# A change to a kernel

A Trainium2 kernel in raw Bass. Each change is traced through the code before it is run; then its result is given, and at the end why.

## The inputs

From the reference program:

~~~python
kernel_name = 'mk_adaln_ffn_d2_seqx_r8_81d26d'
~~~

The reference program's inputs, by name, type and shape:

~~~text
x: float32 [8, 128, 512]
itok_B_0_23: int32 [8]
itok_B_0_15: int32 [8]
L0_cond_W: float32 [512, 512]
L0_cond_b: float32 [512]
L0_cond_lora_As: float32 [32, 512, 16]
L0_cond_lora_Bs: float32 [32, 16, 512]
L0_ffn_A: float32 [4, 16, 512]
L0_ffn_B: float32 [4, 512, 16]
L0_ffn_Wr: float32 [4, 512]
L1_cond_weight: float32 [16, 512, 512]
L1_ffn_W_base: float32 [512, 512]
L1_ffn_b_base: float32 [512]
L1_ffn_W_gate: float32 [8, 512]
L1_ffn_A: float32 [8, 16, 512]
L1_ffn_B: float32 [8, 512, 16]
~~~

## The kernel

This version passes the check below. Parts that the changes do not touch are left out, as marked.

~~~python
import concourse.bass as bass
from concourse import mybir
from contextlib import ExitStack
def adaln_ffn_kernel(nc, xT_dram, xn_dram, head_dram, lora_dram, up0_dram, cond1_dram,
                     mix1_dram, up1_dram, bias1_dram, slots_dram, out_dram):
    fp32 = mybir.dt.float32
    fp32r = mybir.dt.float32r
    i32 = mybir.dt.int32
    ALU = mybir.AluOpType
    ACT = mybir.ActivationFunctionType
    AX = mybir.AxisListType
    P = 128
    NB, T, D = out_dram.shape
    K = D // P
    E0 = 4
    E1 = 8
    R = 16
    U0 = E0 * R
    Q0 = E0 + U0
    Q1 = E1 + E1 * R
    M1 = Q1 + D
    OA = D // 2
    CA = Q1 + OA
    CB = D - OA
    NP = NB // 2
    PLAIN = (0, 2)
    HALF = {0: 1, 2: 0}
    ROUND = [b for b in range(NB) if b not in PLAIN]
    NTH = {b: i for i, b in enumerate(ROUND)}
    NR = NB - 2
    WARM = 8
    LORA_SCALE = 2.0
    FFN0_SCALE = 4.0
    ctx = ExitStack()
    with ctx:
        def sb(name, shape, dt=fp32):
            return ctx.enter_context(nc.sbuf_tensor(name, shape, dt))
        def sem(name):
            return ctx.enter_context(nc.semaphore(name))
        xT = sb("xT", [P, NB, K, T])
        xn = sb("xn", [T, NB, D])
        C_BASE = K * Q0
        C_BIAS = C_BASE + K * D
        C_ID = C_BIAS + K
        C_TIE0 = C_ID + P
        C_TIE1 = C_TIE0 + E0 * E0
        C_MINE = C_TIE1 + E1 * E1
        C_END = C_MINE + NB
        head = sb("head", [P, C_END])
        probe0 = head[:, 0:C_BASE].rearrange("p (k q) -> p k q", k=K)
        bias0 = head[:, C_BIAS:C_ID]
        ident = head[:, C_ID:C_TIE0]
        tie0 = head[:, C_TIE0:C_TIE1]
        tie1 = head[:, C_TIE1:C_MINE]
        mine = head[:, C_MINE:C_END]
        base0 = head[:, C_BASE:C_BASE + K * D].rearrange("p (k d) -> p k d", k=K)
        slots = sb("slots", [1, 2 * NB], i32)
        lora = sb("lora", [P, NB, 2 * K * R])
        warm = sb("warm", [P, D])
        yTf = warm[:].rearrange("p (k t) -> p k t", k=K)
        BROW = (2 * R, 0)
        ROWS = (2 * R + 1, NB * R)
        LB = (0, ROWS[0])
        loraB = sb("loraB", [P, K, sum(ROWS)])
        own_lora = sb("own_lora", [P, NB, Q0])
        left = sb("left", [P, K, NP, R + Q0 + R])
        h0 = [sb(f"h0_{u}", [T, NB, R]) for u in range(2)]
        h0T = [sb(f"h0T_{u}", [NB * R, T]) for u in range(2)]
        hw0 = sb("hw0", [T, NB, 2, U0])
        hw0T = sb("hw0T", [2 * U0, NB, T], fp32r)
        hw0Tb = sb("hw0Tb", [2 * U0, NB, T], fp32r)
        up0f = sb("up0f", [2 * U0, D])
# ... lines 73 to 94 left out
        def route_tiles(tag, nb, e):
            return {n: sb(f"{n}{tag}", [T, nb] + s) for n, s in dict(
                lg=[e], top=[1], low=[e], ex=[e], over=[e, e], ahead=[e, e],
                rank=[e], w=[e], total=[1], inv=[1], gate=[e]).items()}
        UNIT = [(0, 2), (2, NB)]
        r0 = [route_tiles(f"_0{u}", b1 - b0, E0) for u, (b0, b1) in enumerate(UNIT)]
        r1 = route_tiles("_1", 1, E1)
        def mix_part(t, part):
            at = t[:, 0:K * CA] if part == 0 else t[:, K * CA:K * M1]
            return at.rearrange("p (k n) -> p k n", k=K)
        bank = [ctx.enter_context(nc.psum_tensor(f"bank{i}", [P, 512], fp32)) for i in range(8)]
        loraq_ps = [bank[i][0:n, 0:Q0] for i, n in zip((2, 4), ROWS)]
        fold_ps = [bank[i][:, 0:2 * P].rearrange("p (k q) -> p k q", k=2) for i in (4, 7)]
        W0 = 2 * (R + Q0)
        q0_ps = [bank[i][:, 0:(b1 - b0) // 2 * W0].rearrange("p (j w) -> p j w", w=W0)
                 for i, (b0, b1) in zip((5, 6), UNIT)]
        h0T_ps = bank[1][:, 0:T]
        hw0T_ps = [bank[3], bank[4], bank[7]]
        HWU = [(0, 2), (2, 6), (6, NB)]
        delta0_ps = [[bank[2], bank[3]], [bank[3], bank[7]], [bank[3], bank[7]], [bank[3], bank[3]]]
        y_ps = [bank[2] if b == 1 else bank[0] for b in range(NB)]
        yT_ps = bank[1]
        hw1T_ps = [bank[2][:, 0:T] if b < NB - 1 else bank[0][:, 0:T] for b in range(NB)]
        outA_ps = [bank[5][:, 0:CA], bank[6][:, 0:CA]]
        outB_ps = [bank[4][:, 0:CB], bank[7][:, 0:CB]]
        slots_in = sem("slots_in")
        lora_in = [sem(f"lora_in{b}") for b in range(NB)]
        HEAD = [(0, C_BASE + D), (C_BASE + D, C_BASE + 3 * D), (C_BASE + 3 * D, C_END)]
        head_in = [sem(f"head_in{c}") for c in range(len(HEAD))]
        x_in = [sem(f"x_in{j}") for j in range(NP)]
        xn_in = [sem(f"xn_in{j}") for j in range(NP)]
        up0_in = sem("up0_in")
        mix1_in = [sem(f"mix1_in{c}") for c in range(2)]
        up1_in = sem("up1_in")
        bias1_in = sem("bias1_in")
        cond1_in = [sem(f"cond1_in{s}") for s in range(3)]
        warm_zero = sem("warm_zero")
        pads_set = sem("pads_set")
        loraB_pad = sem("loraB_pad")
        leftA_ready = [sem(f"leftA_ready{b}") for b in range(NB)]
        loraB_ready = [sem(f"loraB_ready{u}") for u in range(2)]
        loraq_done = sem("loraq_done")
        own_ready = sem("own_ready")
        fold_done = sem("fold_done")
        left_first = [sem(f"left_first{c}") for c in range(2)]
        left_rest = [sem(f"left_rest{c}") for c in range(2)]
        x0_done = sem("x0_done")
        h0_ready = sem("h0_ready")
        h0T_done = sem("h0T_done")
        h0T_ready = sem("h0T_ready")
        q0_done = sem("q0_done")
# ... lines 146 to 168 left out
        yTf_ready = sem("yTf_ready")
# ... lines 170 to 191 left out
        block = ctx.enter_context(nc.Block())
        def load_lora(eng, b):
            s = eng.value_load(slots[0:1, b:b + 1], min_val=0, max_val=lora_dram.shape[0] - 1)
            eng.dma_start(lora[:, b], lora_dram[bass.ds(s, 1)].rearrange("s p n -> p (s n)")
                          ).then_inc(lora_in[b], 16)
        @block.sync
        def _(sp):
            for c, (c0, c1) in enumerate(HEAD):
                sp.dma_start(head[:, c0:c1], head_dram[:, c0:c1]).then_inc(head_in[c], 16)
            def load_x(j):
                sp.dma_start(xT[:, 2 * j:2 * j + 2], xT_dram[:, 2 * j:2 * j + 2]).then_inc(x_in[j], 16)
            def load_xn(j):
                sp.dma_start(xn[:, 2 * j:2 * j + 2], xn_dram[:, 2 * j:2 * j + 2]).then_inc(xn_in[j], 16)
            def load_cond(b):
                s = sp.value_load(slots[0:1, NB + b:NB + b + 1], min_val=0, max_val=cond1_dram.shape[0] - 1)
                if b - 3 in PLAIN:
                    sp.wait_ge(y_done, b - 2)
                elif b >= 3:
                    sp.wait_ge(cond1_lo, 2 * (NTH[b - 3] + 1))
                sp.dma_start(cond1f[b % 3][:], cond1_dram[bass.ds(s, 1)].rearrange("s p k n -> p (s k) n")
                             ).then_inc(cond1_in[b % 3], 16)
            def load_mix(c):
                cols = slice(0, K * CA) if c == 0 else slice(K * CA, K * M1)
                sp.dma_start(mix1f[:, cols], mix1_dram[:, cols]).then_inc(mix1_in[c], 16)
            sp.wait_ge(slots_in, 16)
            load_lora(sp, 1)
            load_x(0)
            load_x(1)
            load_lora(sp, 4)
            load_lora(sp, 5)
            load_x(2)
            sp.dma_start(up0f[:], up0_dram).then_inc(up0_in, 16)
            load_lora(sp, 6)
            load_lora(sp, 7)
            load_x(3)
            sp.wait_ge(pads_set, 7)
            for row in (U0, U0 + 32):
                sp.dma_start(biasf[row:row + 1], bias1_dram).then_inc(bias1_in, 16)
            load_cond(0)
            load_cond(1)
            load_mix(0)
            load_mix(1)
            sp.dma_start(up1f[:], up1_dram).then_inc(up1_in, 16)
            load_cond(2)
            load_xn(0)
            load_cond(3)
            sp.wait_ge(hw0T_hi, 3)
            sp.dma_start(hw0Tb[0:U0].bitcast(fp32), hw0T[0:U0].bitcast(fp32)).then_inc(hw0Tb_ready, 16)
            load_xn(1)
            load_cond(4)
            load_xn(2)
            load_cond(5)
            load_xn(3)
            load_cond(6)
            load_cond(7)
            sp.wait_ge(out_ready, 2 * NB - 1)
            sp.dma_start(out_dram[NB - 1, :, 0:OA], out_sb[1][:, 0:OA]).then_inc(stored_last[0], 16)
        @block.gpsimd
        def _(pool):
            TT = nc.gpsimd.tensor_tensor
            nc.gpsimd.memset(loraB[:, :, LB[1] + 1:LB[1] + 2 * R], 0.0).then_inc(loraB_pad, 1)
            for u in range(2):
                nc.gpsimd.memset(h0[u][:], 0.0).then_inc(pads_set, 1)
            pool.wait_ge(pads_set, 2)
            for u in range(2):
                nc.gpsimd.memset(h0[u][:, BROW[u] // R, 0:1], 1.0).then_inc(pads_set, 1)
            pool.wait_ge(pads_set, 4)
            nc.gpsimd.memset(biasf[U0:2 * U0], 0.0).then_inc(pads_set, 1)
            nc.gpsimd.memset(up0l[U0:2 * U0].bitcast(fp32), 0.0).then_inc(pads_set, 1)
            nc.gpsimd.memset(hw0Tb[U0:2 * U0].bitcast(fp32), 1.0).then_inc(pads_set, 1)
            pool.wait_ge(hw0_ready, 6)
            pool.wait_ge(mix1_lo[1], 1)
            for c in range(2):
                pool.wait_ge(mix1_hi, c + 2)
                half = slice(c * K // 2 * CA, (c + 1) * K // 2 * CA)
                TT(mix1l[:, half], mix1f[:, half], mix1h[:, half].bitcast(fp32), ALU.subtract).then_inc(mix1_lo[2 * c], 1)
        @block.scalar
        def _(act):
            copy = nc.scalar.copy
            act.dma_start(slots[:], slots_dram).then_inc(slots_in, 16)
            act.wait_ge(slots_in, 16)
            for b in (0, 2, 3):
                load_lora(act, b)
            def left_fold(c):
                src = fold_ps[c][:, :, 0:Q0].rearrange("p k (a q) -> p k a q", a=1)
                ks = slice(2 * c, 2 * c + 2)
                act.wait_ge(fold_done, c + 1)
                copy(left[:, ks, 0:1, R:R + Q0], src).then_inc(left_first[c], 1)
                copy(left[:, ks, 1:NP, R:R + Q0], src.to_broadcast([P, 2, NP - 1, Q0])).then_inc(left_rest[c], 1)
            def h0_copy(u):
                b0, b1 = UNIT[u]
                act.wait_ge(x0_done, u + 1)
                act.wait_ge(pads_set, 4)
                for p in range(2):
                    copy(h0[u][:, b0 + p:b1:2], q0_ps[u][:, :, p * (R + 2 * Q0):p * (R + 2 * Q0) + R]
                         ).then_inc(h0_ready, 1)
            def h0T_copy(u):
                act.wait_ge(h0T_done, u + 1)
                copy(h0T[u][0:ROWS[u]], h0T_ps[0:ROWS[u]]).then_inc(h0T_ready, 1)
            def left_A(b):
                act.wait_ge(lora_in[b], 16)
                at = slice(0, R) if b % 2 == 0 else slice(R + Q0, 2 * R + Q0)
                copy(left[:, :, b // 2, at], lora[:, b, 0:K * R].rearrange("p (k r) -> p k r", k=K)
                     ).then_inc(leftA_ready[b], 1)
            left_A(0)
# ... lines 297 to 303 left out
            left_A(5)
            def cond_hi(b, half):
                p = NTH[b] % 2
                if half == 0:
                    act.wait_ge(cond1_in[b % 3], 16 * (b // 3 + 1))
                    if NTH[b] >= 2:
                        act.wait_ge(y_done, ROUND[NTH[b] - 2] + 1)
                ks = slice(half * K // 2, (half + 1) * K // 2)
                copy(cond1h[p][:, ks], cond1f[b % 3][:, ks]).then_inc(cond1_hi, 1)
            def x_hi(b):
                p = NTH[b] % 2
                act.wait_ge(x1T_ready, 4 + 2 * (b // 2))
                if NTH[b] >= 2:
                    act.wait_ge(y_done, ROUND[NTH[b] - 2] + 1)
                copy(x1h[p][:], xT[:, b]).then_inc(x1_hi, 1)
            rest = slice(K // 2, K)
            def half_high(b):
                act.wait_ge(cond1_in[b], 16)
                copy(cond1h[HALF[b]][:, rest], cond1f[b][:, rest]).then_inc(half_hi, 1)
            def half_x_high(b):
                act.wait_ge(x1T_ready, 2 if b == 0 else 6)
                copy(x1h[HALF[b]][:, rest], xT[:, b, rest]).then_inc(half_x_hi, 1)
            def exp0(u):
                act.wait_ge(low0_ready, u + 1)
                nc.scalar.activation(r0[u]["ex"][:], r0[u]["low"][:], ACT.Exp).then_inc(ex0_ready, 1)
            def hw0T_copy(c):
                b0, b1 = HWU[c]
                act.wait_ge(hw0T_done, c + 1)
                copy(hw0T[:, b0:b1], hw0T_ps[c][:, 0:(b1 - b0) * T].rearrange("p (b t) -> p b t", b=b1 - b0)
                     ).then_inc(hw0T_hi, 1)
            def mix_hi(cols):
                copy(mix1h[:, cols], mix1f[:, cols]).then_inc(mix1_hi, 1)
            def y_copy(b):
                act.wait_ge(y_done, b + 1)
                if b >= 2:
                    act.wait_ge(yT_done, b - 1)
                copy(y_sb[b % 2][:], y_ps[b][:]).then_inc(y_ready, 1)
            def yT_hi_copy(b):
                act.wait_ge(yT_done, b + 1)
                if b >= 3:
                    act.wait_ge(out_done, b - 1)
                copy(yTh[b % 2][:], yT_ps[:].rearrange("p (k t) -> p k t", k=K)).then_inc(yT_hi, 1)
            def yT_copy(b):
                act.wait_ge(yT_done, b + 1)
                copy(yTf, yT_ps[:].rearrange("p (k t) -> p k t", k=K)).then_inc(yTf_ready, 1)
            def exp1(b):
                act.wait_ge(route1_step, ROUTE1 * b + 1)
                act.wait_ge(top1_ready, b + 1)
                nc.scalar.activation(r1["ex"][:, 0], r1["lg"][:, 0], ACT.Exp, bias=r1["top"][:, 0]).then_inc(ex1_ready, 1)
            def hwT_hi(b):
                act.wait_ge(hw1T_done, b + 1)
                copy(hw1Th[b % 2][:], hw1T_ps[b]).then_inc(hw1T_hi, 1)
            def store(b):
                act.wait_ge(out_ready, 2 * (b + 1))
                act.dma_start(out_dram[b], out_sb[b % 2][:]).then_inc(stored[b % 2], 16)
            exp0(0)
            act.wait_ge(up0_in, 16)
            copy(up0h[:], up0f[:]).then_inc(up0_hi, 1)
            left_A(6)
            left_A(7)
            hw0T_copy(0)
            act.wait_ge(bias1_in, 32)
            copy(up0b[U0:2 * U0], biasf[U0:2 * U0]).then_inc(bias1_hi, 1)
            act.wait_ge(up0_lo, 1)
            copy(up0b[0:U0], up0l[0:U0]).then_inc(up0b_lo, 1)
            half_high(0)
            half_x_high(0)
# ... lines 371 to 387 left out
            act.wait_ge(up1_in, 16)
            copy(up1h[:], up1f[:]).then_inc(up1_hi, 1)
            half_x_high(2)
            exp1(0)
# ... lines 392 to 413 left out
            hwT_hi(NB - 2)
            hwT_hi(NB - 1)
            store(NB - 2)
            act.wait_ge(out_ready, 2 * NB)
            act.dma_start(out_dram[NB - 1, :, OA:D], out_sb[1][:, OA:D]).then_inc(stored_last[1], 16)
            for p in range(2):
                act.wait_ge(stored[p], 16 * (NB // 2 - p))
            for c in range(2):
                act.wait_ge(stored_last[c], 16)
        @block.vector
        def _(dve):
            TT = nc.vector.tensor_tensor
            nc.vector.memset(warm[:, 0:P], 0.0).then_inc(warm_zero, 1)
            dve.wait_ge(head_in[2], 16)
            nc.vector.tensor_copy(loraB[:, :, BROW[0]:BROW[0] + 2], bias0.rearrange("p (k a) -> p k a", a=1)
                                  .to_broadcast([P, K, 2])).then_inc(loraB_ready[0], 1)
            def lora_B(u):
                b0, b1 = UNIT[u]
                for b in range(b0, b1):
                    dve.wait_ge(lora_in[b], 16)
                at = LB[u] + b0 * R
                nc.vector.tensor_copy(loraB[:, :, at:at + (b1 - b0) * R].rearrange("p k (b r) -> p k b r", r=R),
                                      lora[:, b0:b1, K * R:].rearrange("p b (k r) -> p k b r", k=K)
                                      ).then_inc(loraB_ready[u], 1)
            def own(u):
                b0, b1 = UNIT[u]
                n = ROWS[u]
                dve.wait_ge(loraq_done, u + 1)
                nc.vector.scalar_tensor_tensor(
                    own_lora[0:n, b0:b1], loraq_ps[u].rearrange("p (a q) -> p a q", a=1).to_broadcast([n, b1 - b0, Q0]),
                    LORA_SCALE, mine[0:n, b0:b1].rearrange("p (b a) -> p b a", a=1).to_broadcast([n, b1 - b0, Q0]),
                    ALU.mult, ALU.mult).then_inc(own_ready, 1)
            def left_fold(c):
                src = fold_ps[c][:, :, 0:Q0].rearrange("p k (a q) -> p k a q", a=1)
                ks = slice(2 * c, 2 * c + 2)
                dve.wait_ge(fold_done, c + 1)
                nc.vector.tensor_copy(left[:, ks, 0:1, R:R + Q0], src).then_inc(left_first[c], 1)
                nc.vector.tensor_copy(left[:, ks, 1:NP, R:R + Q0], src.to_broadcast([P, 2, NP - 1, Q0])
                                      ).then_inc(left_rest[c], 1)
            lora_B(0)
            left_fold(1)
            own(0)
            def route(r, logits, nb, e, tie, chain, at, top_ready, ex_ready, b):
                def after(n):
                    dve.wait_ge(chain, at + n)
# ... lines 459 to 470 left out
                else:
                    nc.vector.reduce_max(r["top"][:].rearrange("p b a -> p (b a)"), logits, AX.X).then_inc(chain, 1)
                TT(r["over"][:], lj, le, ALU.subtract).then_inc(chain, 1)
                if nb > 1:
# ... lines 475 to 486 left out
                after(4)
                nc.vector.reduce_sum(r["total"][:].rearrange("p b a -> p (b a)"), r["w"][:], AX.X).then_inc(chain, 1)
                after(5)
                nc.vector.reciprocal(r["inv"][:], r["total"][:]).then_inc(chain, 1)
                after(6)
            def route0(u):
# ... lines 493 to 504 left out
                for p in range(2):
                    if nb == 2:
                        TT(hw0[:, b0 + p].rearrange("p c (e r) -> p c e r", r=R),
                           q[:, 0, p, E0:Q0].rearrange("p (a e r) -> p a e r", a=1, r=R)
                           .to_broadcast([T, 2, E0, R]),
                           r0[u]["gate"][:, p].rearrange("p (a e d) -> p a e d", a=1, d=1)
                           .to_broadcast([T, 2, E0, R]), ALU.mult).then_inc(hw0_ready, 1)
                    else:
                        for c in range(2):
                            TT(hw0[:, b0 + p:b1:2, c].rearrange("p j (e r) -> p j e r", r=R),
                               q[:, :, p, E0:Q0].rearrange("p j (e r) -> p j e r", r=R),
                               r0[u]["gate"][:, p:nb:2].rearrange("p b (e a) -> p b e a", a=1)
                               .to_broadcast([T, nb // 2, E0, R]), ALU.mult).then_inc(hw0_ready, 1)
            def hw0T_low(c):
                b0, b1 = HWU[c]
                half = slice(U0, 2 * U0)
                dve.wait_ge(hw0T_hi, c + 1)
                TT(hw0T[half, b0:b1], hw0T_ps[c][half, 0:(b1 - b0) * T].rearrange("p (b t) -> p b t", b=b1 - b0),
                   hw0T[half, b0:b1].bitcast(fp32), ALU.subtract).then_inc(hw0T_lo, 1)
            def cond_lo(b, half):
                p = NTH[b] % 2
                dve.wait_ge(cond1_hi, 2 * NTH[b] + half + 1)
                if half == 0 and NTH[b] >= 2:
                    dve.wait_ge(y_done, ROUND[NTH[b] - 2] + 1)
                ks = slice(half * K // 2, (half + 1) * K // 2)
                TT(cond1l[p][:, ks], cond1f[b % 3][:, ks], cond1h[p][:, ks].bitcast(fp32), ALU.subtract
                   ).then_inc(cond1_lo, 1)
            def x_lo(b):
                p = NTH[b] % 2
                dve.wait_ge(x1_hi, NTH[b] + 1)
                if NTH[b] >= 2:
                    dve.wait_ge(y_done, ROUND[NTH[b] - 2] + 1)
                TT(x1l[p][:], xT[:, b], x1h[p][:].bitcast(fp32), ALU.subtract).then_inc(x1_lo, 1)
            def half_low(b):
                n = list(HALF).index(b) + 1
                ks = slice(K // 2, K)
                h, l = cond1h[HALF[b]][:, ks], x1h[HALF[b]][:, ks]
                dve.wait_ge(half_hi, n)
                TT(cond1l[HALF[b]][:, ks], cond1f[b][:, ks], h.bitcast(fp32), ALU.subtract).then_inc(half_lo, 1)
                dve.wait_ge(half_x_hi, n)
                TT(x1l[HALF[b]][:, ks], xT[:, b, ks], l.bitcast(fp32), ALU.subtract).then_inc(half_x_lo, 1)
            def delta_of(b, c):
                return delta0_ps[b // 2][c][:].rearrange("p (k b t) -> p k b t", k=2, b=2)
            def x1_early(b):
                for c in range(2):
                    dve.wait_ge(delta0_done, c + 1)
                    at = xT[:, b, 2 * c:2 * c + 2]
                    TT(at, delta_of(b, c)[:, :, b], at, ALU.add).then_inc(x1T_ready, 1)
            def x1_half(j, c):
                dve.wait_ge(delta0_done, 2 * j + c + 1)
                at = xT[:, 2 * j:2 * j + 2, 2 * c:2 * c + 2].rearrange("p b k t -> p k b t")
                TT(at, delta_of(2 * j, c), at, ALU.add).then_inc(x1T_ready, 1)
            def x1_pair(j):
                for c in range(2):
                    x1_half(j, c)
            def hwT_lo(b):
                dve.wait_ge(hw1T_hi, b + 1)
                TT(hw1Tl[b % 2][:], hw1T_ps[b], hw1Th[b % 2][:].bitcast(fp32), ALU.subtract).then_inc(hw1T_lo, 1)
            def finish(b):
                p = b % 2
                dve.wait_ge(out_done, b + 1)
                if p == 0:
                    dve.wait_ge(xn_in[b // 2], 16)
                if b >= 2:
                    dve.wait_ge(stored[p], 16 * (b // 2))
                TT(out_sb[p][:, 0:OA], outA_ps[p][:, Q1:CA], xn[:, b, 0:OA], ALU.add).then_inc(out_ready, 1)
                if b == NB - 1:
                    dve.wait_ge(out_done, b + 2)
                TT(out_sb[p][:, OA:D], outB_ps[p], xn[:, b, OA:D], ALU.add).then_inc(out_ready, 1)
            def yT_low(b):
                dve.wait_ge(yT_hi, b)
                TT(yTl[b % 2][:], yT_ps[:].rearrange("p (k t) -> p k t", k=K), yTh[b % 2][:].bitcast(fp32),
                   ALU.subtract).then_inc(yT_lo, 1)
            def route1(b):
                p = b % 2
                dve.wait_ge(q1_done, b + 1)
                nc.vector.tensor_copy(r1["lg"][:, 0], outA_ps[p][:, 0:E1]).then_inc(route1_step, 1)
                route(r1, r1["lg"][:], 1, E1, tie1, route1_step, ROUTE1 * b + 1, top1_ready, ex1_ready, b)
                if b >= 2:
                    dve.wait_ge(hw1T_done, b - 1)
                nc.vector.scalar_tensor_tensor(
                    hw1[p][:].rearrange("p (e r) -> p e r", r=R),
                    outA_ps[p][:, E1:Q1].rearrange("p (e r) -> p e r", r=R), r1["inv"][:, 0],
                    r1["w"][:].rearrange("p a e -> p e a").to_broadcast([T, E1, R]), ALU.mult, ALU.mult
                    ).then_inc(hw1_ready, 1)
# ... lines 590 to 639 left out
            yT_low(NB - 2)
            finish(NB - 3)
            yT_low(NB - 1)
            route1(NB - 2)
            route1(NB - 1)
            hwT_lo(NB - 2)
            hwT_lo(NB - 1)
            finish(NB - 2)
            finish(NB - 1)
        @block.tensor
        def _(pe):
            mm = nc.tensor.matmul
            pe.wait_ge(warm_zero, 1)
            for _ in range(WARM):
                mm(bank[5][:, 0:P], warm[:, 0:P], warm[:, 0:P], start=True, stop=True)
            def fold_chunk(kf):
                pe.wait_ge(head_in[(0, 1, 1, 2)[kf]], 16)
                for kc in range(K):
                    last = mm(fold_ps[kc // 2][:, kc % 2], base0[:, kf, kc * P:(kc + 1) * P], head[:, kf * Q0:kf * Q0 + P],
                              start=kf == 0 and kc % 2 == 0, stop=kf == K - 1, skip_group_check=True)
                    if kf == K - 1 and kc % 2:
                        last.then_inc(fold_done, 1)
            def q0_batch(b, ks=range(K)):
                u = 0 if b < 2 else 1
                at = slice(0, R + Q0) if b % 2 == 0 else slice(R, R + Q0 + R)
                to = slice(0, R + Q0) if b % 2 == 0 else slice(R + Q0, W0)
                pe.wait_ge(x_in[b // 2], 16)
                pe.wait_ge(leftA_ready[b], 1)
                for k in ks:
                    pe.wait_ge((left_rest if u else left_first)[k // 2], 1)
                    last = mm(q0_ps[u][:, (b - UNIT[u][0]) // 2, to], xT[:, b, k], left[:, k, b // 2, at],
                              start=k == 0 and b == UNIT[u][0], stop=False, skip_group_check=True)
                return last
            def lora_product(u):
                pe.wait_ge(loraB_ready[0], 2)
                if u:
                    pe.wait_ge(loraB_ready[1], 1)
                    pe.wait_ge(loraB_pad, 1)
                    pe.wait_ge(left_rest[0], 1)
                for k in range(K):
                    last = mm(loraq_ps[u], loraB[:, k, LB[u]:LB[u] + ROWS[u]], probe0[:, k], start=k == 0, stop=k == K - 1)
                last.then_inc(loraq_done, 1)
            def h0_transpose(u):
                pe.wait_ge(h0_ready, 2 * (u + 1))
                nc.tensor.transpose(h0T_ps[0:ROWS[u]], h0[u][:].rearrange("p b r -> p (b r)")[:, 0:ROWS[u]], ident).then_inc(h0T_done, 1)
            def q0_lora(u):
                b0, b1 = UNIT[u]
                pe.wait_ge(own_ready, u + 1)
                pe.wait_ge(h0T_ready, u + 1)
                mm(q0_ps[u][:, :, R:R + 2 * Q0], h0T[u][0:ROWS[u]], own_lora[0:ROWS[u], b0:b1], start=False, stop=True,
                   skip_group_check=True).then_inc(q0_done, 1)
            def hw0_transpose(c):
                b0, b1 = HWU[c]
                pe.wait_ge(hw0_ready, 6 if c else 2)
                for b in range(b0, b1):
                    m = nc.tensor.transpose(hw0T_ps[c][:, (b - b0) * T:(b - b0 + 1) * T],
                                            hw0[:, b].rearrange("p c n -> p (c n)"), ident)
                m.then_inc(hw0T_done, 1)
            def delta0_half(j, c):
                pe.wait_ge(hw0T_lo, (1, 2, 2, 3)[j])
                pe.wait_ge(up0_lo, 1)
                pe.wait_ge(pads_set, 7)
                if j == 1:
                    if c == 0:
                        pe.wait_ge(x1T_ready, 4)
                    else:
                        pe.wait_ge(hw0T_lo, 3)
                elif j == 2:
                    pe.wait_ge(x1T_ready, 4 + c + 1)
                elif j == 3:
                    pe.wait_ge(x1T_ready, 4 + 2 + 1 + 2 * c)
                for k in (2 * c, 2 * c + 1):
                    ps = delta0_ps[j][c][:, k % 2 * 2 * T:(k % 2 + 1) * 2 * T]
                    cols = slice(k * P, (k + 1) * P)
                    mm(ps, up0h[:, cols], hw0T[:, 2 * j:2 * j + 2], start=True, stop=False)
                    last = mm(ps, up0l[:, cols], hw0T[:, 2 * j:2 * j + 2], start=False, stop=True)
                last.then_inc(delta0_done, 1)
            def y_plain(b, half):
                if half == 0:
                    pe.wait_ge(cond1_in[b % 3], 16 * (b // 3 + 1))
                    if b >= 2:
                        pe.wait_ge(y_ready, b)
                pe.wait_ge(x1T_ready, 2 * b + half + 1 if b < 2 else 2 * (b // 2) + 3 + half)
                if half and b in HALF:
                    p, n = HALF[b], list(HALF).index(b) + 1
                    pe.wait_ge(half_hi, n)
                    pe.wait_ge(half_x_hi, n)
                    for k in range(K // 2, K):
                        mm(y_ps[b][:], x1h[p][:, k], cond1h[p][:, k], start=False, stop=False)
                    pe.wait_ge(half_lo, n)
                    for k in range(K // 2, K):
                        mm(y_ps[b][:], x1h[p][:, k], cond1l[p][:, k], start=False, stop=False)
                    pe.wait_ge(half_x_lo, n)
                    for k in range(K // 2, K):
                        last = mm(y_ps[b][:], x1l[p][:, k], cond1h[p][:, k], start=False, stop=k == K - 1)
                    last.then_inc(y_done, 1)
                    return
                for k in range(half * K // 2, (half + 1) * K // 2):
                    last = mm(y_ps[b][:], xT[:, b, k], cond1f[b % 3][:, k], start=k == 0, stop=k == K - 1)
                if half:
                    last.then_inc(y_done, 1)
            def y_product(b, half):
                n = NTH[b]
                p = n % 2
                if half == 0:
# ... lines 745 to 748 left out
                    for k in range(K):
                        mm(y_ps[b][:], x1h[p][:, k], cond1h[p][:, k], start=k == 0, stop=False)
                    pe.wait_ge(cond1_lo, 2 * n + 1)
                    for k in range(K // 2):
                        mm(y_ps[b][:], x1h[p][:, k], cond1l[p][:, k], start=False, stop=False)
                else:
                    pe.wait_ge(x1_lo, n + 1)
                    for k in range(K):
                        mm(y_ps[b][:], x1l[p][:, k], cond1h[p][:, k], start=False, stop=False)
                    pe.wait_ge(cond1_lo, 2 * n + 2)
                    for k in range(K // 2, K):
                        last = mm(y_ps[b][:], x1h[p][:, k], cond1l[p][:, k], start=False, stop=k == K - 1)
                    last.then_inc(y_done, 1)
            def hw_transpose(b):
                pe.wait_ge(hw1_ready, b + 1)
                if b == 0:
                    pe.wait_ge(y_ready, 2)
                if 1 <= b < NB - 1:
                    pe.wait_ge(hw1T_lo, b)
                if b == NB - 1:
                    pe.wait_ge(y_ready, NB)
                nc.tensor.transpose(hw1T_ps[b], hw1[b % 2][:], ident).then_inc(hw1T_done, 1)
            def out_parts(b):
                return (outA_ps[b % 2][:, Q1:CA], slice(0, OA)), (outB_ps[b % 2], slice(OA, D))
            def add_delta0(b, parts=(0, 1)):
                if b == 0:
                    pe.wait_ge(hw0Tb_ready, 16)
                    pe.wait_ge(up0b_lo, 1)
                    pe.wait_ge(bias1_lo, 1)
                    pe.wait_ge(pads_set, 7)
                for ps, cols in [out_parts(b)[i] for i in parts]:
                    mm(ps, hw0T[:, b], up0h[:, cols], start=False, stop=False, skip_group_check=True)
                    mm(ps, hw0Tb[:, b], up0b[:, cols], start=False, stop=False, skip_group_check=True)
            def low_rank(b, each=False):
                p = b % 2
                if b == 0:
                    pe.wait_ge(up1_lo, 1)
                pe.wait_ge(hw1T_lo, b + 1)
                for ps, cols in out_parts(b):
                    mm(ps, hw1Th[p][:], up1h[:, cols], start=False, stop=False, skip_group_check=True)
                    mm(ps, hw1Th[p][:], up1l[:, cols], start=False, stop=False, skip_group_check=True)
                    m = mm(ps, hw1Tl[p][:], up1h[:, cols], start=False, stop=True, skip_group_check=True)
                    if each:
                        m.then_inc(out_done, 1)
                if not each:
                    m.then_inc(out_done, 1)
            def y_transpose(b):
                pe.wait_ge(y_ready, b + 1)
                if b == 1:
                    pe.wait_ge(yTf_ready, 1)
                if b >= 2:
                    pe.wait_ge(yT_lo, b - 1)
                for k in range(K):
                    m = nc.tensor.transpose(yT_ps[:, k * T:(k + 1) * T], y_sb[b % 2][:, k * P:(k + 1) * P], ident)
                m.then_inc(yT_done, 1)
            def mix_chunk(b, part, k):
                ps = (outA_ps, outB_ps)[part][b % 2]
                h, l = mix_part(mix1h, part), mix_part(mix1l, part)
                mm(ps, yTh[b % 2][:, k], h[:, k], start=k == 0, stop=False, skip_group_check=True)
                mm(ps, yTh[b % 2][:, k], l[:, k], start=False, stop=False, skip_group_check=True)
                return mm(ps, yTl[b % 2][:, k], h[:, k], start=False, stop=k == K - 1, skip_group_check=True)
            def mix_plain(b, part, ks=range(K)):
                ps = (outA_ps, outB_ps)[part][b % 2]
                for k in ks:
                    m = mm(ps, yTf[:, k], mix_part(mix1f, part)[:, k], start=k == 0, stop=k == K - 1,
                           skip_group_check=True)
                return m
            def banks_free(b):
                if b >= 2:
                    pe.wait_ge(out_ready, 2 * (b - 1))
            def mix_first(b, amid=None):
                pe.wait_ge(yT_lo, b)
                banks_free(b)
                for k in range(K):
                    if k == K // 2 and amid:
                        amid()
                    m = mix_chunk(b, 0, k)
                m.then_inc(q1_done, 1)
            def mix_second(b):
                for k in range(K):
                    mix_chunk(b, 1, k)
            for kf in range(K):
                fold_chunk(kf)
            lora_product(0)
            for half in (range(0, 2), range(2, 4)):
                for b in range(2):
                    last = q0_batch(b, half)
            last.then_inc(x0_done, 1)
            q0_batch(2, range(0, 2))
            h0_transpose(0)
            q0_batch(2, range(2, 4))
            q0_batch(3, range(0, 2))
            q0_lora(0)
            q0_batch(3, range(2, 4))
            for b in range(4, 6):
                q0_batch(b)
            hw0_transpose(0)
            q0_batch(6)
            lora_product(1)
            for c in range(2):
                delta0_half(0, c)
            q0_batch(7).then_inc(x0_done, 1)
            y_plain(0, 0)
            h0_transpose(1)
# ... lines 853 to 856 left out
            y_product(1, 1)
            pe.wait_ge(yTf_ready, 1)
            pe.wait_ge(mix1_in[0], 16)
            mix_plain(0, 0, range(0, 2))
# ... lines 861 to 918 left out
def kernel(x, itok_B_0_23, itok_B_0_15, L0_cond_W, L0_cond_b, L0_cond_lora_As, L0_cond_lora_Bs, L0_ffn_A, L0_ffn_B,
# ... lines 920 to 924 left out
    P = 128
    def rows(a):
        a = np.asarray(a)
        n, d = a.shape
        return np.ascontiguousarray(a.T.reshape(d // P, P, n).transpose(1, 0, 2))
    x = np.asarray(x)
    NB, T, D = x.shape
    K = D // P
    W = np.asarray(L0_cond_W)
    As, Bs = np.asarray(L0_cond_lora_As), np.asarray(L0_cond_lora_Bs)
    S, _, R = As.shape
    A0, B0, Wr = np.asarray(L0_ffn_A), np.asarray(L0_ffn_B), np.asarray(L0_ffn_Wr)
    A1, B1, Wg = np.asarray(L1_ffn_A), np.asarray(L1_ffn_B), np.asarray(L1_ffn_W_gate)
    V = np.asarray(L1_cond_weight)
    E0, E1 = Wr.shape[0], Wg.shape[0]
    CA = E1 + E1 * R + D // 2
    def tie(e):
        least = np.float32(np.finfo(np.float32).tiny)
        return np.tile(-least * np.tril(np.ones((e, e), np.float32), -1).reshape(1, e * e), (P, 1))
    mine = np.repeat(np.eye(NB, dtype=np.float32), R, 0)
    mine[2 * R, 0:2] = 0.5
    mine[0, 2:NB] = 0.5
    mix = rows(np.concatenate([Wg, A1.reshape(E1 * R, D), np.asarray(L1_ffn_W_base)]))
    arrays = {
        "xT": x.reshape(NB, T, K, P).transpose(3, 0, 2, 1),
        "xn": x.transpose(1, 0, 2),
        "head": np.concatenate([rows(np.concatenate([Wr, A0.reshape(E0 * R, D)])).reshape(P, -1),
                                W.reshape(K, P, D).transpose(1, 0, 2).reshape(P, K * D),
                                np.asarray(L0_cond_b).reshape(K, P).T, np.eye(P, dtype=np.float32),
                                tie(E0), tie(E1), mine], 1),
        "lora": np.concatenate([As.reshape(S, K, P, R).transpose(0, 2, 1, 3).reshape(S, P, K * R),
                                Bs.reshape(S, R, K, P).transpose(0, 3, 2, 1).reshape(S, P, K * R)], 2),
        "up0": np.tile(B0.transpose(0, 2, 1).reshape(E0 * R, D), (2, 1)),
        "cond1": V.transpose(0, 2, 1).reshape(V.shape[0], K, P, D).transpose(0, 2, 1, 3),
        "mix1": np.concatenate([mix[:, :, :CA].reshape(P, -1), mix[:, :, CA:].reshape(P, -1)], 1),
        "up1": B1.transpose(0, 2, 1).reshape(E1 * R, D),
        "bias1": np.asarray(L1_ffn_b_base).reshape(1, D),
        "slots": np.concatenate([np.asarray(itok_B_0_23), np.asarray(itok_B_0_15)]).reshape(1, 2 * NB).astype(np.int32),
    }
    nc = bacc.Bacc("TRN2", target_bir_lowering=False, num_devices=1)
    ins, args = {}, []
    for name, a in arrays.items():
        a = np.ascontiguousarray(a)
        ins[f"{name}_dram"] = a
        args.append(nc.dram_tensor(f"{name}_dram", a.shape, mybir.dt.from_np(a.dtype), kind="ExternalInput").ap())
    args.append(nc.dram_tensor("out_dram", (NB, T, D), mybir.dt.float32, kind="ExternalOutput").ap())
# ... lines 971 to 974 left out
~~~

## The check

Each version is built for the chip and then run in the instruction-level simulator with its race detector on. The run must end, and the outputs must be finite and agree with the reference within bounds. A version can fail by a data race, a semaphore race, a deadlock, NaN or inf, wrong values, a read of memory that it has not written, or a refusal by the build. The simulator fills memory that was never written with NaN and refuses most reads of bytes that still belong to an earlier tile.

## Change 1, to the kernel above

~~~diff
--- before.py
+++ after.py
@@ -39,25 +39,24 @@
             return ctx.enter_context(nc.semaphore(name))
         xT = sb("xT", [P, NB, K, T])
         xn = sb("xn", [T, NB, D])
-        C_BASE = K * Q0
-        C_BIAS = C_BASE + K * D
+        C_BIAS = K * (Q0 + D)
         C_ID = C_BIAS + K
         C_TIE0 = C_ID + P
         C_TIE1 = C_TIE0 + E0 * E0
         C_MINE = C_TIE1 + E1 * E1
         C_END = C_MINE + NB
         head = sb("head", [P, C_END])
-        probe0 = head[:, 0:C_BASE].rearrange("p (k q) -> p k q", k=K)
+        chunks = head[:, 0:C_BIAS].rearrange("p (k n) -> p k n", k=K)
+        probe0 = chunks[:, :, 0:Q0]
         bias0 = head[:, C_BIAS:C_ID]
         ident = head[:, C_ID:C_TIE0]
         tie0 = head[:, C_TIE0:C_TIE1]
         tie1 = head[:, C_TIE1:C_MINE]
         mine = head[:, C_MINE:C_END]
-        base0 = head[:, C_BASE:C_BASE + K * D].rearrange("p (k d) -> p k d", k=K)
+        base0 = chunks[:, :, Q0:Q0 + D]
         slots = sb("slots", [1, 2 * NB], i32)
         lora = sb("lora", [P, NB, 2 * K * R])
-        warm = sb("warm", [P, D])
-        yTf = warm[:].rearrange("p (k t) -> p k t", k=K)
+        yTf = sb("yTf", [P, K, T])
         BROW = (2 * R, 0)
         ROWS = (2 * R + 1, NB * R)
         LB = (0, ROWS[0])
@@ -119,8 +118,9 @@
         outB_ps = [bank[4][:, 0:CB], bank[7][:, 0:CB]]
         slots_in = sem("slots_in")
         lora_in = [sem(f"lora_in{b}") for b in range(NB)]
-        HEAD = [(0, C_BASE + D), (C_BASE + D, C_BASE + 3 * D), (C_BASE + 3 * D, C_END)]
+        HEAD = [(0, Q0 + D), (Q0 + D, 3 * (Q0 + D)), (3 * (Q0 + D), C_END)]
         head_in = [sem(f"head_in{c}") for c in range(len(HEAD))]
+        x0_in = [sem(f"x0_in{b}") for b in range(2)]
         x_in = [sem(f"x_in{j}") for j in range(NP)]
         xn_in = [sem(f"xn_in{j}") for j in range(NP)]
         up0_in = sem("up0_in")
@@ -128,8 +128,9 @@
         up1_in = sem("up1_in")
         bias1_in = sem("bias1_in")
         cond1_in = [sem(f"cond1_in{s}") for s in range(3)]
-        warm_zero = sem("warm_zero")
         pads_set = sem("pads_set")
+        ones_pad = sem("ones_pad")
+        ones_set = sem("ones_set")
         loraB_pad = sem("loraB_pad")
         leftA_ready = [sem(f"leftA_ready{b}") for b in range(NB)]
         loraB_ready = [sem(f"loraB_ready{u}") for u in range(2)]
@@ -215,7 +216,8 @@
                 sp.dma_start(mix1f[:, cols], mix1_dram[:, cols]).then_inc(mix1_in[c], 16)
             sp.wait_ge(slots_in, 16)
             load_lora(sp, 1)
-            load_x(0)
+            for b in range(2):
+                sp.dma_start(xT[:, b:b + 1], xT_dram[:, b:b + 1]).then_inc(x0_in[b], 16)
             load_x(1)
             load_lora(sp, 4)
             load_lora(sp, 5)
@@ -224,7 +226,7 @@
             load_lora(sp, 6)
             load_lora(sp, 7)
             load_x(3)
-            sp.wait_ge(pads_set, 7)
+            sp.wait_ge(pads_set, 3)
             for row in (U0, U0 + 32):
                 sp.dma_start(biasf[row:row + 1], bias1_dram).then_inc(bias1_in, 16)
             load_cond(0)
@@ -251,11 +253,8 @@
             TT = nc.gpsimd.tensor_tensor
             nc.gpsimd.memset(loraB[:, :, LB[1] + 1:LB[1] + 2 * R], 0.0).then_inc(loraB_pad, 1)
             for u in range(2):
-                nc.gpsimd.memset(h0[u][:], 0.0).then_inc(pads_set, 1)
-            pool.wait_ge(pads_set, 2)
-            for u in range(2):
-                nc.gpsimd.memset(h0[u][:, BROW[u] // R, 0:1], 1.0).then_inc(pads_set, 1)
-            pool.wait_ge(pads_set, 4)
+                nc.gpsimd.memset(h0[u][:], 0.0).then_inc(ones_pad, 1)
+            pool.wait_ge(ones_pad, 2)
             nc.gpsimd.memset(biasf[U0:2 * U0], 0.0).then_inc(pads_set, 1)
             nc.gpsimd.memset(up0l[U0:2 * U0].bitcast(fp32), 0.0).then_inc(pads_set, 1)
             nc.gpsimd.memset(hw0Tb[U0:2 * U0].bitcast(fp32), 1.0).then_inc(pads_set, 1)
@@ -270,7 +269,11 @@
             copy = nc.scalar.copy
             act.dma_start(slots[:], slots_dram).then_inc(slots_in, 16)
             act.wait_ge(slots_in, 16)
-            for b in (0, 2, 3):
+            load_lora(act, 0)
+            act.wait_ge(ones_pad, 2)
+            for u in range(2):
+                copy(h0[u][:, BROW[u] // R, 0:1], nc.const_aps.tensor(1.0, (T, 1), fp32)).then_inc(ones_set, 1)
+            for b in (2, 3):
                 load_lora(act, b)
             def left_fold(c):
                 src = fold_ps[c][:, :, 0:Q0].rearrange("p k (a q) -> p k a q", a=1)
@@ -281,7 +284,7 @@
             def h0_copy(u):
                 b0, b1 = UNIT[u]
                 act.wait_ge(x0_done, u + 1)
-                act.wait_ge(pads_set, 4)
+                act.wait_ge(ones_set, 2)
                 for p in range(2):
                     copy(h0[u][:, b0 + p:b1:2], q0_ps[u][:, :, p * (R + 2 * Q0):p * (R + 2 * Q0) + R]
                          ).then_inc(h0_ready, 1)
@@ -345,7 +348,7 @@
                 copy(yTh[b % 2][:], yT_ps[:].rearrange("p (k t) -> p k t", k=K)).then_inc(yT_hi, 1)
             def yT_copy(b):
                 act.wait_ge(yT_done, b + 1)
-                copy(yTf, yT_ps[:].rearrange("p (k t) -> p k t", k=K)).then_inc(yTf_ready, 1)
+                copy(yTf[:], yT_ps[:].rearrange("p (k t) -> p k t", k=K)).then_inc(yTf_ready, 1)
             def exp1(b):
                 act.wait_ge(route1_step, ROUTE1 * b + 1)
                 act.wait_ge(top1_ready, b + 1)
@@ -423,7 +426,6 @@
         @block.vector
         def _(dve):
             TT = nc.vector.tensor_tensor
-            nc.vector.memset(warm[:, 0:P], 0.0).then_inc(warm_zero, 1)
             dve.wait_ge(head_in[2], 16)
             nc.vector.tensor_copy(loraB[:, :, BROW[0]:BROW[0] + 2], bias0.rearrange("p (k a) -> p k a", a=1)
                                   .to_broadcast([P, K, 2])).then_inc(loraB_ready[0], 1)
@@ -649,13 +651,13 @@
         @block.tensor
         def _(pe):
             mm = nc.tensor.matmul
-            pe.wait_ge(warm_zero, 1)
+            zeros = nc.const_aps.tensor(0.0, (P, P), fp32)
             for _ in range(WARM):
-                mm(bank[5][:, 0:P], warm[:, 0:P], warm[:, 0:P], start=True, stop=True)
+                mm(bank[5][:, 0:P], zeros, zeros, start=True, stop=True)
             def fold_chunk(kf):
                 pe.wait_ge(head_in[(0, 1, 1, 2)[kf]], 16)
                 for kc in range(K):
-                    last = mm(fold_ps[kc // 2][:, kc % 2], base0[:, kf, kc * P:(kc + 1) * P], head[:, kf * Q0:kf * Q0 + P],
+                    last = mm(fold_ps[kc // 2][:, kc % 2], base0[:, kf, kc * P:(kc + 1) * P], chunks[:, kf, 0:P],
                               start=kf == 0 and kc % 2 == 0, stop=kf == K - 1, skip_group_check=True)
                     if kf == K - 1 and kc % 2:
                         last.then_inc(fold_done, 1)
@@ -663,7 +665,7 @@
                 u = 0 if b < 2 else 1
                 at = slice(0, R + Q0) if b % 2 == 0 else slice(R, R + Q0 + R)
                 to = slice(0, R + Q0) if b % 2 == 0 else slice(R + Q0, W0)
-                pe.wait_ge(x_in[b // 2], 16)
+                pe.wait_ge(x0_in[b] if b < 2 else x_in[b // 2], 16)
                 pe.wait_ge(leftA_ready[b], 1)
                 for k in ks:
                     pe.wait_ge((left_rest if u else left_first)[k // 2], 1)
@@ -698,7 +700,7 @@
             def delta0_half(j, c):
                 pe.wait_ge(hw0T_lo, (1, 2, 2, 3)[j])
                 pe.wait_ge(up0_lo, 1)
-                pe.wait_ge(pads_set, 7)
+                pe.wait_ge(pads_set, 3)
                 if j == 1:
                     if c == 0:
                         pe.wait_ge(x1T_ready, 4)
@@ -775,7 +777,7 @@
                     pe.wait_ge(hw0Tb_ready, 16)
                     pe.wait_ge(up0b_lo, 1)
                     pe.wait_ge(bias1_lo, 1)
-                    pe.wait_ge(pads_set, 7)
+                    pe.wait_ge(pads_set, 3)
                 for ps, cols in [out_parts(b)[i] for i in parts]:
                     mm(ps, hw0T[:, b], up0h[:, cols], start=False, stop=False, skip_group_check=True)
                     mm(ps, hw0Tb[:, b], up0b[:, cols], start=False, stop=False, skip_group_check=True)
@@ -830,10 +832,8 @@
             for kf in range(K):
                 fold_chunk(kf)
             lora_product(0)
-            for half in (range(0, 2), range(2, 4)):
-                for b in range(2):
-                    last = q0_batch(b, half)
-            last.then_inc(x0_done, 1)
+            q0_batch(0)
+            q0_batch(1).then_inc(x0_done, 1)
             q0_batch(2, range(0, 2))
             h0_transpose(0)
             q0_batch(2, range(2, 4))
@@ -948,8 +948,8 @@
     arrays = {
         "xT": x.reshape(NB, T, K, P).transpose(3, 0, 2, 1),
         "xn": x.transpose(1, 0, 2),
-        "head": np.concatenate([rows(np.concatenate([Wr, A0.reshape(E0 * R, D)])).reshape(P, -1),
-                                W.reshape(K, P, D).transpose(1, 0, 2).reshape(P, K * D),
+        "head": np.concatenate([np.concatenate([rows(np.concatenate([Wr, A0.reshape(E0 * R, D)])),
+                                                W.reshape(K, P, D).transpose(1, 0, 2)], 2).reshape(P, -1),
                                 np.asarray(L0_cond_b).reshape(K, P).T, np.eye(P, dtype=np.float32),
                                 tie(E0), tie(E1), mine], 1),
         "lora": np.concatenate([As.reshape(S, K, P, R).transpose(0, 2, 1, 3).reshape(S, P, K * R),
~~~

### Trace

1. The diff in order.
 - `head` becomes per-chunk blocks of Q0 + D, with `probe0` and `base0` as views of `chunks`. `warm` goes and `yTf` becomes its own tensor.
 - `HEAD` cuts move. `x0_in[0..1]`, `ones_pad` and `ones_set` are added; `warm_zero` goes.
 - SP loads batches 0 and 1 of `xT` by two DMAs and waits `pads_set` 3.
 - Pool zeroes `h0[u]` on `ones_pad`. ACT writes the ones from a constant, counts `ones_set`, then loads LoRA slots 2 and 3.
 - `h0_copy` waits `ones_set`; `yT_copy` writes `yTf[:]`.
 - DVE loses its memset. PE warms on constant zeros in bank 5, and `fold_chunk` streams `chunks[:, kf, 0:P]`.
 - `q0_batch` waits `x0_in[b]` for b < 2. Two PE waits drop from 7 to 3. Batches 0 and 1 run whole, one after the other.
 - The host packs `head` to match.

2. Head layout. D = 512 from K = 4 and the 512-column banks (`y_ps[b][:]` takes D columns), Q0 = 4 + 64 = 68, so a block is 580 columns and `C_BIAS` = 4 * 580 = 2320, the same as the former 272 + 2048. On the host `rows(...)` gives (P, 4, 68) and W gives (P, 4, 512). Joined on axis 2 and flattened, chunk k holds probes at 580k to 580k+67 and base at 580k+68 to 580k+579. That is what `chunks[:, :, 0:Q0]` and `chunks[:, :, Q0:Q0 + D]` read. The tail (4, 128, 16, 64, 8) keeps its order, and the total width is still `C_END`.

3. Does each head read wait for the right DMA? Cuts are 0-580, 580-1740 and 1740-C_END. `fold_chunk` waits `(0, 1, 1, 2)[kf]`: chunk 0 ends at 580, chunks 1 and 2 fill 580-1740, chunk 3 starts at 1740. All match. `probe0[:, k]` is now spread over three DMAs instead of the first one. `lora_product(0)` runs after all four `fold_chunk` calls on PE, so head_in[0], [1] and [2] were all passed there. `bias0` (2320 on) and `mine` are in the third DMA, for which DVE waits `head_in[2]`; `ident` is likewise covered for PE.

4. Fold columns. The moving operand is 128 wide: 68 probe columns and 60 base columns of the same chunk. Both `left_fold` copies read `[:, :, 0:Q0]`, so columns 68-127 go unused. For kf = 3 the read covers 1740-1867, loaded by DMA 2. The stationary slice is `base0[:, kf, kc*P:(kc+1)*P]`, whose largest end is 512, inside the view. Values are unchanged.

5. `warm` and `yTf`. `yTf` is [P, 4, T] with T = 128 (`ident` serves the transposes of T rows): 2048 bytes per partition, equal to `warm`. Its first write is `yT_copy(0)` and `mix_plain` reads it after `yTf_ready`. The former aliasing of warm-up reads with the later write disappears. `yTf[:, k]` on a tensor handle is indexed as `yTh[b % 2][:, k]` is. No growth of space.

6. Warm-up constants. Who writes the zeros before PE reads them with no wait? `nc.const_aps.tensor(0.0, (P, P), fp32)` is a library constant filled outside the printed kernel. The Trainium skill does not say how the constants are filled. No printed line of the kernel writes that region, so no later writer races. The operand is SBUF fp32 for both sides, 128 by 128, and the output is fp32 in one bank. A repeated read is plain element steps along a partition; dim 0 still has to step over partitions. Even the product's value is unused: bank 5 is restarted in step 7.

7. Bank 5 accumulation after reordering. W0 = 2 * 84 = 168. Batch 0 writes columns 0-83 and batch 1 writes 84-167. `start` is true only for b = 0, k = 0. The Trainium skill's PSUM page states that this clears the bits of the whole bank in the quadrants written, so warm-up bits in 0-127 go. Batch 1, k = 0 then finds clear bits and overwrites; k = 1 to 3 add. `q0_lora(0)` adds on 16-151 with start False, all written before. Batch 0's partial sums are never cleared in between. `x0_done` rides on batch 1's last matmul, and the TensorE page has matmuls complete in program order, so batch 0 is covered.

8. Can the new order stall? `q0_batch(0)` needs left_first[0] (ACT) and left_first[1] (DVE). DVE's `lora_B(0)` waits only for LoRA loads 0 and 1, then `left_fold(1)` waits `fold_done`, already given by PE; `own(0)` follows. ACT's `left_fold(0)` call is in omitted lines; PE needed left_first[0] at the same point before. Batch 0 now needs left_first[1] before batch 1's first half, and DVE gives that with no need of any q0 product. No cycle appears.

9. x loads. Each `x0_in[b]` receives one 16 and is awaited at 16. The destinations `xT[:, 0:1]` and `xT[:, 1:2]` are disjoint. `x_in[0]` gets no increment now: does anything wait on it? The only printed waiter is `q0_batch`, which takes `x_in` only for b >= 2, index 1 to 3. DVE's `x1_early` overwrites `xT` of batches 0 and 1 after `delta0_done`, which PE raises after passing both `x0_in` waits. `y_plain` follows `x1T_ready`. Closed on printed lines.

10. Ones. Pool: two memsets on `ones_pad` reach 2. ACT waits 2, then writes `h0[0][:, 2, 0:1]` and `h0[1][:, 0, 0:1]`, both [T, 1] from a (T, 1) constant. Without that wait the memset could land over the one; the wait is there. `h0_copy(0)` writes batches 0-1 of `h0[0]`, `h0_copy(1)` batches 2-7 of `h0[1]`: no overlap with the ones. PE reads `h0[0]` columns 0-32 after `h0_ready` 2, and the ACT copies that raise it come after `ones_set` 2. So zeros, ones and data are all ordered before the transpose. `h0[1]` likewise at `h0_ready` 4. A 1.0 fp32 constant is assumed to be among those provided.

11. `pads_set`. Increments are now exactly three: `biasf`, `up0l`, `hw0Tb`. Waits for 3 in SP, `delta0_half` and `add_delta0` need all three, so no subset can satisfy them. Formerly 2 + 2 + 3 = 7. No printed wait for 4 or 7 remains. Omitted lines cannot be checked.

12. ACT's wait for `ones_pad` stands before loads 2 and 3. Pool reaches that count with three memsets and no wait, so ACT cannot be held. Removing DVE's memset takes away only `warm_zero`, whose one waiter is gone. Semaphores grow by three (four new, one removed), far from evident pressure.

13. Weighing. Layout, bank 5 bits, semaphore counts and the ones chain all close. The riskiest new access is the read of library constants, above all PE's unwaited zeros; it rests on constants filled before the block, while the ones write itself is closed by `act.wait_ge(ones_pad, 2)`. A pass is forecast.

Verdict before the run: it passes the check (chance of passing: 91 in 100).

### Result

The version passed the check. It also gave the right result on a Trainium2 chip.

## Why change 1 passed

A near version failed with a data race:

~~~text
RaceCondition: Serialization hazard (Pool instruction with Q7 core 4 writing SBUF partitions 64-79 then Pool instruction with Q7 core 0 writing SBUF partitions 64-79): the earlier instruction is Pool instruction #7 and engine Pool is only synchronized with Pool instructions through #4 when the current instruction issues; two Q7 cores both reading, or both writing, the same 16 SBUF partitions at the same time can corrupt data and hang the Pool engine (seen on trn2 hardware). Make the Pool engine wait for the earlier instruction's completion before it issues the current one.
Earlier instruction:
[cut]
~~~

From that version to this one:

~~~diff
--- before.py
+++ after.py
@@ -255,4 +255,5 @@
             for u in range(2):
                 nc.gpsimd.memset(h0[u][:], 0.0).then_inc(ones_pad, 1)
+            pool.wait_ge(ones_pad, 2)
             nc.gpsimd.memset(biasf[U0:2 * U0], 0.0).then_inc(pads_set, 1)
             nc.gpsimd.memset(up0l[U0:2 * U0].bitcast(fp32), 0.0).then_inc(pads_set, 1)
~~~

The riskiest place is Pool's switch from full-height memsets to ones that start at partition 64. `nc.gpsimd.memset(h0[u][:], 0.0)` starts at partition 0, so Q7 core 4 writes partitions 64-79. `nc.gpsimd.memset(biasf[U0:2 * U0], 0.0)` has U0 = 64 and counts its cores from there, so core 0 writes the same 64-79. The tensors differ, but the partitions meet.

The deciding rule comes from the message: two Q7 cores both writing the same 16 SBUF partitions need Pool to wait for the earlier instruction. The Trainium skill's GPSIMD page supports the mechanism: consecutive Pool instructions are no barrier between cores.

Before the change, `pool.wait_ge(pads_set, 4)` stood in front of the `biasf` memset. The change removes it, together with the Pool memsets of the ones, and puts `pool.wait_ge(ones_pad, 2)` in its place. The near version lacks only that line. Its message names core 4 of instruction #7 and core 0 on partitions 64-79, likely the memset of `h0[1]` and that of `biasf`.

The earlier `loraB` memset raises `loraB_pad`, which this wait does not count. Each core takes its shares in order, so completion of the `h0` memsets covers it. The three later-half memsets all start at 64 and keep one core map.

The trace in hindsight. The forecast was right, but the trace did not close the risk that the near version shows. Step 10 counts "two memsets on `ones_pad` reach 2" and tests only ACT's wait; no step asks why Pool itself waits, or compares the start partitions 0 and 64. Step 13 ranks "the read of library constants" as riskiest.

Steps 2 to 4, 7 and 11 recount correctly: 580 columns per block, 168 columns in bank 5, three increments of `pads_set`. Step 6 and the constant in step 10 rested on a guess about library constants; the passing run settles both. Steps 8, 9 and 11 left doubts over omitted lines (ACT's `left_fold(0)` call, `x_in[0]`, old `pads_set` counts), which the pass also settles.

To carry over. When an edit moves memsets off Pool or changes their semaphore, list consecutive Pool instructions with different start partitions, map each Q7 core from its operand's start, and find the Pool wait between any two that put different cores on the same 16 partitions, even where the tensors differ.
